# A change to a kernel

A Trainium2 kernel in raw Bass. Each change is traced through the code before it is run; then its result is given, and at the end why.

## The inputs

From the reference program:

~~~python
kernel_name = 'mk_pixart_resid_d2_seqx_r2_9dcc82'
~~~

The reference program's inputs, by name, type and shape:

~~~text
x: float32 [4, 2048, 512]
ctx_1024: float32 [4, 154, 512]
condB_tau: float32 [4]
fside_BxS2_0: float32 [4, 154]
L0_xcond_Wq: float32 [512, 512]
L0_xcond_bq: float32 [512]
L0_xcond_Wk: float32 [512, 512]
L0_xcond_bk: float32 [512]
L0_xcond_Wv: float32 [512, 512]
L0_xcond_bv: float32 [512]
L0_xcond_Wo: float32 [512, 512]
L0_xcond_bo: float32 [512]
L0_ffn_gate_weight: float32 [32, 512]
L0_ffn_gate_up_proj: float32 [32, 768, 512]
L0_ffn_down_proj: float32 [32, 512, 384]
L1_xcond_Wq: float32 [512, 512]
L1_xcond_bq: float32 [512]
L1_xcond_Wk: float32 [512, 512]
L1_xcond_bk: float32 [512]
L1_xcond_Wv: float32 [512, 512]
L1_xcond_bv: float32 [512]
L1_xcond_Wo: float32 [512, 512]
L1_xcond_bo: float32 [512]
L1_ffn_routing_token: float32 [512]
L1_ffn_light_gamma: float32 [512]
L1_ffn_light_w1: float32 [512, 256]
L1_ffn_light_b1: float32 [256]
L1_ffn_light_w2: float32 [256, 512]
L1_ffn_light_b2: float32 [512]
L1_ffn_heavy_gamma: float32 [512]
L1_ffn_heavy_w1: float32 [512, 2048]
L1_ffn_heavy_b1: float32 [2048]
L1_ffn_heavy_w2: float32 [2048, 512]
L1_ffn_heavy_b2: float32 [512]
~~~

## The kernel

This version passes the check below. Parts that the changes do not touch are left out, as marked.

~~~python
from contextlib import ExitStack
import math
import concourse.bass as bass
from concourse import mybir
F32 = mybir.dt.float32
F32R = mybir.dt.float32r
BF16 = mybir.dt.bfloat16
I32 = mybir.dt.int32
ALU = mybir.AluOpType
ACT = mybir.ActivationFunctionType
AX = mybir.AxisListType.X
P = 128
B, SEQ, D = 4, 2048, 512
NTOK = B * SEQ
# ... lines 15 to 21 left out
TG = 4
GTOK = TG * P
NG = NTOK // GTOK
NT = NTOK // P
E, F, CAP, TOPK = 32, 384, 512, 8
# ... lines 27 to 33 left out
XW = D + E
# ... lines 35 to 60 left out
def constants(nc, ctx, c):
    c["ident"] = ctx.enter_context(nc.sbuf_tensor("ident", [P, P], F32))
    c["ps"] = ctx.enter_context(nc.psum_tensor("ps", [P, 8, 512], F32))
    with ExitStack() as own:
# ... lines 65 to 67 left out
        def _(pool):
            pool.memset(c["ident"][:], 0.0).then_inc(s["zero"], 1)
            pool.wait_ge(s["zero"], 1)
            pool.affine_select(out=c["ident"][:], in_=c["ident"][:], compare_op=ALU.not_equal, fill=1.0,
                               base=0, pattern=[[-1, P]], channel_multiplier=1)
def reached(engine, sem, value):
    if not (isinstance(value, int) and value <= 0):
        engine.wait_ge(sem, value)
def context_view(c):
    return c["pr"][:].rearrange("p k h n -> p (k h n)").rearrange("p (k b n) -> p k b n", k=DC, b=B)
def kv_tables(nc, ctx, tag, c=None):
    def sb(name, shape, dt=F32):
        return ctx.enter_context(nc.sbuf_tensor(f"{tag}_{name}", shape, dt))
# ... lines 81 to 105 left out
        for at, rows_of in ((0, k["high"]), (DK, k["high"]), (2 * DK, k["low"])):
# ... lines 107 to 141 left out
def key_value_phase(nc, a, scr, c):
    with ExitStack() as ctx:
        def sb(name, shape, dt=F32):
            return ctx.enter_context(nc.sbuf_tensor(f"kv_{name}", shape, dt))
# ... lines 146 to 154 left out
        def _(sp):
# ... lines 156 to 162 left out
            for l in range(2):
                sp.dma_start(scr[f"vt{l}"].rearrange("b t d -> t b d"),
                             zero[:].unsqueeze(1).to_broadcast([TROWS, B, D])).then_inc(s["cleared"], 16)
# ... lines 166 to 189 left out
        def _(dve):
            dve.memset(zero[:], 0.0).then_inc(s["zeroed"], 1)
            dve.wait_ge(s["tau_in"], 32)
            dve.tensor_scalar(k["tau"][:], k["tau"][:], 1.0 / math.sqrt(DK), None, ALU.mult).then_inc(s["scaled"], 1)
            dve.wait_ge(s["scaled"], 1)
            for j in range(KV_JOBS):
                bank = j % 8
                if j == 8:
                    dve.wait_ge(s["delta_in"], 16)
                    dve.tensor_scalar(delta[:], delta[:], 1.0 / math.sqrt(DK), None, ALU.mult).then_inc(s["dscaled"], 1)
# ... lines 200 to 202 left out
                    dve.tensor_tensor(dlow[:], delta[:], dhigh[:].bitcast(F32), ALU.subtract).then_inc(s["dlow"], 1)
                    dve.wait_ge(s["wv_in"], 32)
                dve.wait_ge(s["matmul"], j + 1)
                if j < 8:
                    n, half = j % 4, j // 4
                    two = slice(2 * half, 2 * half + 2)
                    for b in (2 * half, 2 * half + 1):
                        dve.tensor_scalar(k["kf"][:, j % 2, b % 2, :], ps[:, bank, (b % 2) * KEYS:(b % 2 + 1) * KEYS],
                                          k["bk"][:, n:n + 1], k["tau"][:, b:b + 1], ALU.add, ALU.mult).then_inc(s["kf"], 1)
# ... lines 212 to 214 left out
                    op = dve.tensor_tensor(k["low"][:, two, n, :], k["kf"][:, j % 2],
                                           k["high"][:, two, n, :].bitcast(F32), ALU.subtract)
# ... lines 217 to 221 left out
def token_phase(nc, l, a, scr, c, x_in, x_rows):
    gate = l == 0
    with ExitStack() as ctx:
        def sb(name, shape, dt=F32):
            return ctx.enter_context(nc.sbuf_tensor(f"t{l}_{name}", shape, dt))
        def operands(name, shape):
            return [ctx.enter_context(nc.sbuf_tensor(f"t{l}_{name}_{part}", shape, F32R, align_bytes=OPERAND_ALIGN))
# ... lines 229 to 242 left out
        negmax, total, inv = (sb(n, [P, UNITS, HG]) for n in ("negmax", "total", "inv"))
        stat, mv = sb("stat", [P, 2, TG, 6]), sb("mv", [P, 2, TG, 2])
        ve, rstd = sb("ve", [P, 2, TG]), sb("rstd", [P, 2, TG])
        half, eps, tick = (sb(n, [P, TG]) for n in ("half", "eps", "tick"))
        z = sb("z", [P, TG, D if gate else XS])
        if gate:
            zT = sb("zT", [P, TG, D])
            wg = sb("wg", [P, DC, E])
            part = sb("part", [P, GTOK])
# ... lines 252 to 258 stand in the diff
            ssq, rn, score = sb("ssq", [P, TG]), sb("rn", [P, TG]), sb("score", [P, TG])
        ps = c["ps"]
        s = Sems(nc, ctx, f"t{l}",
                 "w_in wo_in wq_high wq_low wo_high wo_low k_in0 k_in1 k_in2 k_in3 v_in0 v_in1 v_in2 v_in3 x_first0 x_first1 x_first2 x_first3 x_in xbo_in ready ones x_stored z_stored "
                 "stacked0 stacked1 stacked2 stacked3 x_stats x_mv x_ve x_rstd xn xbo xnT_mm xnT_high xnT_low "
                 "q_mm q_out q_high q_low scored negmax shared exped inv normed p_mm pTm pTt pv oT_high oT_out proj resid "
                 "s_stats s_mv s_ve s_rstd xl z z_mm zT_dve zT_act side_mm top "
                 "others shifted shared_out picked stepped carried chosen summed inverted weighted w_stored "
                 "ssq ssq_c rn score dot part_mm part logit")
        block = ctx.enter_context(nc.Block())
# ... lines 269 to 275 left out
        PER = NG // B
        Q_NEXT, Q_OWN = {10: 0, 14: 1}, {0: 2, 2: 3}
        O_AT = {4: 0, 6: 1, 8: 2, 12: 3}
        V = (15, 24, 2, 7) if gate else (15, 23, 3, 6)
        X = (12, 14, 18, 20) if gate else (12, 16, 18, 20)
        Z = (3, 5, 8, 22)
        GP = 28
        GT = 30
        OL = (23, 30, 4, 9) if gate else (17, 27, 5, 9)
        RES = (12, 16, 20, 27)
# ... lines 286 to 292 stand in the diff
        SS = (14, 17, 24, 29) if gate else (13, 21, 28, 31)
        NZ = (0, 0, 1, 1) if gate else (3, 7, 10, 13)
        DOT = (15, 21, 22, 24)
        SSQ = 23
        SCO = 26
        PT = (11, 19, 28, 3) if gate else (11, 19, 27, 4)
        OO = (16, 26, 2, 7) if gate else (15, 24, 4, 7)
        QO = (24, 0, 2, 6) if gate else (22, 0, 3, 7)
        XT = (11, 14, 18, 19) if gate else (12, 16, 17, 20)
        ZA = (5, 24)
# ... lines 303 to 312 left out
        def turns(engine, body):
            def flagged(i, n, par, before, batch):
                body(i, par, 0 <= n - 2 < NG, 0 <= n - 1 < NG, 0 <= n < NG, n + 1 < NG, n + 2 < NG, before, batch)
            for n in (-1, 0, 1):
                flagged(n, n, n % 2, 0, 0)
            with engine.Fori(0, NG // PER - 1) as m:
                for r in range(PER):
                    flagged(PER * m + 2 + r, 2 + r, r % 2, m + (1 + r) // PER, m + (2 + r) // PER)
            for n in range(NG - 2, NG + 2):
                flagged(n, n, n % 2, (n - 1) // PER, n // PER)
        def unrolled(body):
            for n in range(-1, NG + 2):
                body(n, n % 2, 0 <= n - 2 < NG, 0 <= n - 1 < NG, 0 <= n < NG, n + 1 < NG, n + 2 < NG, (n - 1) // PER, n // PER)
        def x_bank(j, k):
            return FIRST[k] if isinstance(j, int) and j == 0 else T_BANK
        def last(j):
            return isinstance(j, int) and j == NG - 1
# ... lines 330 to 333 left out
        def z_of(j):
            return z if gate or j < NG - 1 else c["z_last"]
# ... lines 336 to 348 left out
        def _(sp):
# ... lines 350 to 374 left out
            def store_z(j):
# ... lines 376 to 378 left out
                elif j < NG - 1:
# ... lines 380 to 391 left out
            def store_weights(j):
                sp.wait_ge(s["weighted"], j + 1)
                sp.dma_start(rows(scr["xw"], j)[:, :, D:XW], weight[:]).then_inc(s["w_stored"], 16)
# ... lines 395 to 403 left out
            def first_layer(i, par, prev2, prev, cur, nxt, nxt2, before, batch):
                if i == NG:
                    sp.wait_ge(s["xnT_mm"], DC * NG)
                    sp.dma_start(x[:], a["WkT1"].rearrange("(k p) n -> p k n", p=P)).then_inc(c["key_weights_in"], 16)
                    sp.wait_ge(s["p_mm"], UNITS * NG)
# ... lines 409 to 468 left out
                if nxt and cur and (i + 1) % PER == 0:
                    load_keys(sp, i + 1, 2)
            unrolled(first_layer if gate else second_layer)
            sp.wait_ge(s["z_stored"], 16 * NG if gate else 16 * (NG - 1))
            sp.wait_ge(s["x_stored"], 16 * NG)
            if gate:
                store_weights(NG - 1)
                sp.wait_ge(s["w_stored"], 16 * NG)
        @block.gpsimd
# ... lines 478 to 484 stand in the diff
            def rstd_of(which, kind, n):
                pool.wait_ge(s[kind + "_mv"], TG * n + TG)
                pool.tensor_tensor(ve[:, which, :], mv[:, which, :, 1], eps[:], ALU.add).then_inc(s[kind + "_ve"], 1)
                pool.wait_ge(s[kind + "_ve"], n + 1)
                pool.tensor_tensor(rstd[:, which, :], ve[:, which, :], half[:],
                                   ALU.pow).then_inc(s[kind + "_rstd"], 1)
            def weight_low(w, raw, k, name):
                pool.tensor_tensor(w[1][:, k, :], raw[:, k, 0:D], w[0][:, k, :].bitcast(F32),
                                   ALU.subtract).then_inc(s[name], 1)
            def query_low(j, n):
# ... lines 495 to 500 stand in the diff
                pool.tensor_tensor(main, main, inv[:, v, :].unsqueeze(2).to_broadcast([P, HG, P]),
                                   ALU.mult).then_inc(s["normed"], 1)
                pool.tensor_tensor(tails[:, v % 4, :].rearrange("p (n h) -> p h n", h=HG), tail,
                                   inv[:, v, :].unsqueeze(2).to_broadcast([P, HG, KTAIL]),
                                   ALU.mult).then_inc(s["normed"], 1)
            def turn(i, par, prev2, prev, cur, nxt, nxt2, before, batch):
                if isinstance(i, int) and i == -1:
                    for k in range(DC):
                        if k == AHEAD:
# ... lines 510 to 520 left out
                for st in range(UNITS):
# ... lines 522 to 524 left out
                    for at in (2 * st, 2 * st + 1):
# ... lines 526 to 528 left out
                            if st == 0 and prev:
                                normalize(i - 1, UNITS - 1)
                        if at == RX and cur and nxt:
                            rstd_of(0, "x", i + 1)
                        if at == RS and prev:
                            rstd_of(1, "s", i - 1)
                        if at == RN and prev2 and not gate:
                            pool.wait_ge(s["ssq_c"], i - 1)
                            pool.tensor_tensor(rn[:], ssq[:], half[:], ALU.pow).then_inc(s["rn"], 1)
                        if at == QL[0] and nxt:
# ... lines 539 to 549 stand in the diff
                for t in tiles:
                    dve.bn_stats(stat[:, which, t, :], src[:, t, :]).then_inc(s[kind + "_stats"], 1)
                if TG - 1 not in tiles:
                    return
                dve.wait_ge(s[kind + "_stats"], TG * n + TG)
                dve.memset(tick[:], 0.0)
                for t in range(TG):
                    dve.bn_aggr(mv[:, which, t, :], stat[:, which, t, :]).then_inc(s[kind + "_mv"], 1)
            def normed(which, kind, n, src, dst, done, tiles):
                dve.wait_ge(s[kind + "_rstd"], n + 1)
                for t in tiles:
                    dve.tensor_scalar(dst[:, t, 0:D], src[:, t, :], mv[:, which, t, 0:1],
# ... lines 562 to 568 stand in the diff
                dve.tensor_reduce(negmax[:, u, :],
                                  flat[:, at:at + HG * APART].rearrange("p (h n) -> p h n", h=HG)[:, :, 0:KEYS],
                                  AX, ALU.max, negate=True).then_inc(s["negmax"], 1)
            def query_high(j, n):
                dve.wait_ge(s["q_out"], DC * j + n + 1)
                if n >= 2:
                    dve.wait_ge(s[f"stacked{n - 2}"], STACK * (j + 1))
                else:
                    reached(dve, s[f"stacked{n + 2}"], STACK * j)
                high_of(dve, qhigh[:, n % 2, :], qT[:, n % 2, :]).then_inc(s["q_high"], 1)
# ... lines 579 to 594 left out
            def x_low(j, k):
                dve.wait_ge(s["xnT_high"], DC * j + k + 1)
                dve.tensor_tensor(xnT[1][:, k, :], ps[:, x_bank(j, k), :], xnT[0][:, k, :].bitcast(F32),
                                  ALU.subtract).then_inc(s["xnT_low"], 1)
            def o_low(i, par, g):
                dve.wait_ge(s["oT_high"], GROUPS * i + g + 1)
                k = o_slot(par, g)
                dve.tensor_tensor(oT[1][:, k, :], ps[:, B_BANK, :], oT[0][:, k, :].bitcast(F32),
                                  ALU.subtract).then_inc(s["oT_out"], 1)
            def z_turned(j, k):
                dve.wait_ge(s["z_mm"], DC * j + k + 1)
                if k == 0:
                    reached(dve, s["part_mm"], j)
                dve.tensor_copy(zT[:, k, :], ps[:, z_bank(j, k), :]).then_inc(s["zT_dve"], 1)
            def logits(j):
                dve.wait_ge(s["side_mm"], j + 1)
                reached(dve, s["picked"], j)
                dve.tensor_reduce(logit[:], ps[:, T_BANK, :].rearrange("p (t k e) -> p t e k", k=DC, e=E),
                                  AX, ALU.add).then_inc(s["logit"], 1)
                dve.wait_ge(s["logit"], j + 2)
                dve.memset(tick[:], 0.0)
                for t in range(TG):
                    op = dve.max(top[:, t, :], logit[:, t, :])
                op.then_inc(s["top"], 1)
            def mark(j):
                dve.wait_ge(s["top"], j + 1)
# ... lines 621 to 649 stand in the diff
                                         scalar=0.0, op0=ALU.mult, op1=ALU.add,
                                         accum_out=score[:, t:t + 1]).then_inc(s["dot"], 1)
            def turn(i, par, prev2, prev, cur, nxt, nxt2, before, batch):
                j = i - 2
                if isinstance(i, int) and i == 0:
                    dve.wait_ge(s["w_in"], W_IN)
                for at in range(2 * UNITS):
                    st = at // 2
                    if at % 2:
                        if st < 3 and prev:
# ... lines 660 to 668 left out
                    if at in OL[:2] and cur:
                        o_low(i, par, OL.index(at))
                    if at in OL[2:] and prev:
                        o_low(i - 1, 1 - par, OL.index(at))
                    if at in RES and prev:
                        residual(i - 1, RES.index(at))
                    if at in XL and nxt:
                        x_low(i + 1, XL.index(at))
                    if at in ZD and gate and prev2:
                        z_turned(j, 2 * ZD.index(at))
                    if at == QH[0] and nxt:
                        query_high(i + 1, 0)
                        if not cur:
                            query_high(0, 1)
                    if at in QH[1:] and cur and (i, at) != (0, QH[1]):
                        query_high(i, QH.index(at))
# ... lines 685 to 691 stand in the diff
                        if at == SX[0] and cur:
                            dve.wait_ge(s["x_in"], 16 * (i + 1))
                        for t in range(TG):
                            if at == SX[t]:
                                if not cur:
                                    dve.wait_ge(c["x_first"][t] if gate else s[f"x_first{t}"], 16)
                                statistics(0, "x", i + 1, x, (t,))
                        for t in range(TG):
                            if at == NX[t]:
                                normed(0, "x", i + 1, x, x, "xn", (t,))
                    if at in SS and prev:
                        t = SS.index(at)
                        dve.wait_ge(s["resid"], TG * (i - 1) + t + 1)
                        statistics(1, "s", i - 1, xs, (t,))
                    if prev2:
                        if at == NZ[0]:
                            if gate or j < NG - 1:
# ... lines 709 to 714 left out
                    if prev2 and not gate:
                        if at in DOT:
                            t = DOT.index(at)
                            dve.wait_ge(s["xl"], TG * j + t + 1)
                            dot(j, t)
                        if at == SSQ:
                            dve.wait_ge(s["ssq"], TG * (i - 1))
                            dve.tensor_scalar(ssq[:], ssq[:], 1e-24, 1.0 / D, ALU.max, ALU.mult).then_inc(s["ssq_c"], 1)
                        if at == SCO:
                            dve.wait_ge(s["dot"], TG * (i - 1))
                            dve.tensor_copy(z_of(j)[:, :, D], score[:]).then_inc(s["score"], 1)
# ... lines 726 to 732 stand in the diff
            def query_out(j, n):
                act.wait_ge(s["q_mm"], DC * j + n + 1)
                reached(act, s["q_low"], DC * j + n - 1)
                act.activation(qT[:, n % 2, :], ps[:, A_BANK, :], ACT.Identity,
                               bias=bq[:, n:n + 1]).then_inc(s["q_out"], 1)
            def o_out(i, par, g):
                act.wait_ge(s["pv"], GROUPS * i + g + 1)
                reached(act, s["proj"], TG * (i - 1) if g < 2 else TG * i)
                act.copy(oT[0][:, o_slot(par, g), :], ps[:, B_BANK, :]).then_inc(s["oT_high"], 1)
# ... lines 742 to 765 left out
            def share_out(j):
                act.wait_ge(s["shifted"], j + 1)
                act.activation(share[:], share[:], ACT.Exp).then_inc(s["shared_out"], 1)
# ... lines 769 to 782 left out
            def turn(i, par, prev2, prev, cur, nxt, nxt2, before, batch):
# ... lines 784 to 790 left out
                for at in range(2 * UNITS):
# ... lines 792 to 805 left out
                    for v, later in zip(PA, PL):
                        if at == 2 * v + 7 + later and cur:
                            p_out(i, v)
                    if at in PT[:3] and cur:
                        p_tail_out(i, PT.index(at))
                    if at in OO[:2] and cur:
                        o_out(i, par, OO.index(at))
                    if at in OO[2:] and prev:
                        o_out(i - 1, 1 - par, OO.index(at))
# ... lines 815 to 825 left out
                    if at in QO[1:] and cur:
                        query_out(i, QO.index(at))
                    if at in XT and nxt:
                        x_turned(i + 1, XT.index(at))
                    if at in ZA and gate and prev2:
                        z_turned(j, 2 * ZA.index(at) + 1)
                    if at == PART and gate and prev2:
                        part_out(j)
                    if at == WEX and gate and 0 <= j - 1:
                        share_out(j - 1)
                    if at in SQ and not gate and prev2:
                        square(j, SQ.index(at))
# ... lines 838 to 843 left out
            unrolled(turn)
            if gate:
                share_out(NG - 1)
        @block.tensor
        def _(pe):
# ... lines 849 to 903 left out
            def project(j, par, t, chunks, cur, nxt):
                if 0 in chunks:
                    if t and last(j):
                        pe.wait_ge(s["exped"], UNITS * NG)
# ... lines 908 to 932 left out
            def z_turn(j, k, cur, nxt):
                if k == 0:
                    pe.wait_ge(s["z"], TG * (j + 1))
                    pe.wait_ge(s["logit"], j + 1)
# ... lines 937 to 949 left out
            def gate_parts(j):
                pe.wait_ge(s["zT_dve"], 2 * j + 2)
                pe.wait_ge(s["zT_act"], 2 * j + 2)
                for k in range(DC):
                    mm = pe.matmul(ps[k * E:(k + 1) * E, T_BANK, :], wg[:, k, :], zT[:, k, :],
# ... lines 955 to 961 left out
            def turn(i, par, prev2, prev, cur, nxt, nxt2, before, batch):
# ... lines 963 to 977 left out
                for at in range(2 * UNITS):
# ... lines 979 to 986 left out
                    if at in V[:2] and cur:
                        values(i, V.index(at), batch)
                    if at in V[2:] and prev:
                        values(i - 1, V.index(at), before)
                    if at in X and nxt:
                        x_turn(i + 1, X.index(at), prev2)
                    if at in Z and gate and prev2:
                        z_turn(i - 2, Z.index(at), cur, nxt)
# ... lines 995 to 1003 left out
            unrolled(turn)
LOOK = P + 4
EXPERT_SEMS = ("ready wgu_in wd_in idx put_idx gathered0 gathered1 scattered x_mm x_high xT weight gu_mm silu "
# ... lines 1007 to 1013 left out
        at = (n % 2) * LOOK
# ... lines 1015 to 1017 left out
def ranks(dve, c, s, m, bank):
# ... lines 1019 to 1023 left out
    dve.tensor_tensor(four(rel), four(c["slot_no"]), looked[:, :, :, P + 2], ALU.subtract).then_inc(s["rel"], 1)
    dve.tensor_tensor(four(off), four(c["slot_no"]), looked[:, :, :, P + 1], ALU.mult).then_inc(s["off"], 1)
    dve.wait_ge(s["rel"], m + 1)
    dve.tensor_tensor(four(rel), four(rel), looked[:, :, :, P + 3], ALU.subtract).then_inc(s["rel2"], 1)
# ... lines 1028 to 1030 left out
    dve.tensor_tensor(le[:].rearrange("p (b n) w -> p b n w", b=2), looked[:, :, :, 0:P],
                      four(rel).unsqueeze(3).to_broadcast([P, 2, 2, P]), ALU.is_le).then_inc(s["le"], 1)
# ... lines 1033 to 1039 left out
def split_gate_up(dve, c, s, e, q, k):
# ... lines 1041 to 1043 left out
    if k < DC - 1:
        dve.wait_ge(s["wgu_high"], DC * e + k + 1)
        dve.tensor_tensor(wgu[1][:, k, :], wgu_in[:, k, :], wgu[0][:, k, :].bitcast(F32),
                          ALU.subtract).then_inc(s["wgu_low"], 1)
def split_weights(dve, c, s, e, q, step):
    reached(dve, s["d_mm"], CC * (e - 1))
    if step == 0:
        split_gate_up(dve, c, s, e, q, 0)
        split_gate_up(dve, c, s, e, q, 1)
    elif step == 1:
# ... lines 1054 to 1059 left out
def low_weights(pool, c, s, e, q):
# ... lines 1061 to 1063 left out
    pool.tensor_tensor(wgu[1][:, DC - 1, :], c["wgu_in"][:, DC - 1, :],
                       wgu[0][:, DC - 1, :].bitcast(F32), ALU.subtract).then_inc(s["wgu_low"], 1)
    for f in range(FC):
        pool.wait_ge(s["wd_high"], FC * e + f + 1)
        pool.tensor_tensor(wd[1][:, f, :], c["wd_in"][:, f, :], wd[0][:, f, :].bitcast(F32),
                           ALU.subtract).then_inc(s["wd_low"], 1)
def stand(pool, c, q, n):
    pool.tensor_tensor(c["tick"][:, q, n:n + 1], c["one"][:], c["one"][:], ALU.add)
def gather(pool, scr, c, s, e, q, first, xe):
    if not first:
        pool.wait_ge(s["x_mm"], DC * (e - 1))
        pool.wait_ge(s["weight"], e - 1)
# ... lines 1076 to 1092 left out
def expert_slots_phase(nc, a, scr, c):
    BIG = 65536.0
    HB = 4
    with ExitStack() as ctx:
        def sb(name, shape, dt=F32):
            return ctx.enter_context(nc.sbuf_tensor(f"r_{name}", shape, dt))
# ... lines 1099 to 1103 left out
        whole = sb("whole", [NT + 1, E], I32)
        parts = sb("parts", [NT + 1, 2, E])
# ... lines 1106 to 1108 left out
        s = Sems(nc, ctx, "r", "wv_in tau_in tail scaled kf khigh matmul evacuated lowered valued stored "
                               "made step count_mm counted0 counted1 based parted "
# ... lines 1111 to 1135 left out
        def _(pool):
# ... lines 1137 to 1150 left out
            made(pool.affine_select(out=falls[:], in_=falls[:], compare_op=ALU.not_equal, fill=1.0, base=0,
                                    pattern=[[-1, NT + 1]], channel_multiplier=1))
            made(pool.affine_select(out=falls[:], in_=falls[:], compare_op=ALU.not_equal, fill=-1.0, base=1,
# ... lines 1154 to 1165 left out
            for j in range(8):
# ... lines 1167 to 1172 left out
                pool.tensor_tensor(k["low"][:, two, n, :], k["kf"][:, j % 4], k["high"][:, two, n, :].bitcast(F32),
                                   ALU.subtract).then_inc(s["lowered"], 1)
# ... lines 1175 to 1201 left out
        def _(dve):
            steps = [0]
            def link(op):
                steps[0] += 1
                op.then_inc(s["step"], 1)
                dve.wait_ge(s["step"], steps[0])
# ... lines 1208 to 1221 left out
            link(dve.tensor_copy(base[:], ps[0:NT + 1, HB, 0:E]))
# ... lines 1223 to 1225 left out
            dve.tensor_tensor(parts[:, 1, :], base[:], parts[:, 0, :], ALU.subtract).then_inc(s["parted"], 1)
            dve.wait_ge(s["falls_mm"], 1)
            dve.tensor_copy(table[:, :, P + 2:LOOK].rearrange("t e w -> t w e"),
                            ps[0:NT + 1, HB + 1, 0:2 * E].rearrange("t (w e) -> t w e", e=E)).then_inc(s["tabled"], 1)
# ... lines 1230 to 1245 left out
        def _(pe):
            pe.wait_ge(s["made"], TRI_MADE)
            for e in range(E):
                mm = pe.matmul(ps[0:NT, (HB + e // 4) % 8, (e % 4) * P:(e % 4 + 1) * P], c["step_up"][:, :, e], tri[:],
# ... lines 1250 to 1256 left out
            def bases_between(j):
                if j == 2:
# ... lines 1259 to 1261 left out
                    pe.matmul(ps[0:NT + 1, HB, 0:E], ramp_b[:], table[0:NT, :, P - 1], start=True,
                              stop=True).then_inc(s["based"], 1)
                if j == 4:
                    pe.wait_ge(s["parted"], 1)
                    pe.matmul(ps[0:NT + 1, HB + 1, 0:2 * E], falls[:], parts[:].rearrange("t w e -> t (w e)"), start=True,
# ... lines 1267 to 1277 left out
def expert_phase(nc, a, scr, c):
    with ExitStack() as ctx:
        def sb(name, shape, dt=F32):
            return ctx.enter_context(nc.sbuf_tensor(f"e_{name}", shape, dt))
        def operands(name, shape, q=""):
            return [ctx.enter_context(nc.sbuf_tensor(f"e_{name}_{part}{q}", shape, F32R, align_bytes=OPERAND_ALIGN))
# ... lines 1284 to 1289 left out
        weight = [sb(f"weight{q}", [P, CC]) for q in range(2)]
# ... lines 1291 to 1296 left out
        def turns(engine, body):
            body(0, True, False, (True, True))
            with engine.Fori(1, E // 2 - 2) as j:
                body(j, False, False, (True, True))
            body(E // 2 - 2, False, False, (True, False))
            body(E // 2 - 1, False, True, (False, False))
# ... lines 1303 to 1309 left out
        def _(sp):
            def turn(j, first, last, ahead):
# ... lines 1312 to 1314 left out
                else:
                    sp.wait_ge(s["x_mm"], DC * (E - 1))
                    sp.wait_ge(s["weight"], E - 1)
                    sp.dma_start(c["x_sum"][:], a["WqT1"].rearrange("(k p) n -> p k n", p=P)).then_inc(
                        c["second_wq_in"], 16)
            turns(sp, turn)
        @block.gpsimd
        def _(pool):
# ... lines 1323 to 1334 left out
            def turn(j, first, last, ahead):
# ... lines 1336 to 1343 left out
            turns(pool, turn)
            pool.wait_ge(s["scattered"], 16 * CC * E)
        @block.vector
        def _(dve):
            def transposed(e, q, chunks):
                for k in chunks:
# ... lines 1350 to 1352 left out
                    dve.tensor_tensor(xT[q][1][:, k, :], ps[:, 4 + k % 2, :], xT[q][0][:, k, :].bitcast(F32),
                                      ALU.subtract).then_inc(s["xT"], 1)
            def token_weights(e, q):
                dve.wait_ge(s[f"gathered{q}"], arrivals(e, q) * 16 * CC)
                dve.tensor_scalar(weight[q][:].unsqueeze(2), xe[q][:, :, bass.ds(D + e, 1)], 1.0, None,
                                  ALU.mult).then_inc(s["weight"], 1)
            transposed(0, 0, range(DC))
            token_weights(0, 0)
            def expert(e, q, first, last, ahead):
                for f in range(FC):
# ... lines 1363 to 1365 left out
                    dve.tensor_tensor(h[:], sig[:, (FC * q + f) % 2, :], ps[:, b + 1, :], ALU.mult).then_inc(s["h"], 1)
# ... lines 1367 to 1369 left out
                    dve.tensor_tensor(hT[1][:, f, :], h[:], hT[0][:, f, :].bitcast(F32),
                                      ALU.subtract).then_inc(s["hT"], 1)
# ... lines 1372 to 1383 left out
            def turn(j, first, last, ahead):
                expert(2 * j, 0, first, False, ahead[0])
                expert(2 * j + 1, 1, first, last, ahead[1])
            turns(dve, turn)
        @block.scalar
        def _(act):
            def expert(e, q, first, last):
# ... lines 1391 to 1396 left out
                act.wait_ge(s["weight"], e + 1)
                for n in range(CC):
                    act.wait_ge(s["d_mm"], CC * e + n + 1)
                    act.activation(y[q][:, n, :], ps[:, down_bank(q, n), :], ACT.Copy,
                                   scale=weight[q][:, n:n + 1]).then_inc(s["y"], 1)
            def turn(j, first, last, ahead):
                expert(2 * j, 0, first, False)
                expert(2 * j + 1, 1, first, last)
            turns(act, turn)
        @block.tensor
        def _(pe):
# ... lines 1408 to 1420 left out
            def expert(e, q, first, last, ahead):
                pe.wait_ge(s["wgu_low"], DC * e + DC)
                pe.wait_ge(s["xT"], DC * e + DC)
                for f in range(FC):
# ... lines 1425 to 1435 left out
                    if not last and f == 1:
                        pe.wait_ge(s["ranked"], min(e + 3, E) if isinstance(e, int) else e + 3)
# ... lines 1438 to 1459 left out
            def turn(j, first, last, ahead):
                expert(2 * j, 0, first, False, ahead[0])
                expert(2 * j + 1, 1, first, last, ahead[1])
            turns(pe, turn)
def mixed_phase(nc, a, scr, c, out):
    LC = LIGHT // P
    R = P // B
    C = SEQ // R
# ... lines 1468 to 1475 left out
    with ExitStack() as ctx:
        def sb(name, shape, dt=F32):
            return ctx.enter_context(nc.sbuf_tensor(f"l_{name}", shape, dt))
        def operands(name, shape):
            return [ctx.enter_context(nc.sbuf_tensor(f"l_{name}_{part}", shape, F32R, align_bytes=OPERAND_ALIGN))
# ... lines 1481 to 1490 left out
        top, smax, na, shift, above, part, cap, lse = (sb(n, [P, 1]) for n in ("top", "smax", "na", "shift", "above",
                                                                               "part", "cap", "lse"))
        ones, wide, wideT, share = sb("ones", [P, R]), sb("wide", [P, 1, R]), sb("wideT", [P, 1, R]), sb("share", [P, C])
        u, below, equal, run, sel, pos, plain = (sb(n, [P, C]) for n in ("u", "below", "equal", "run", "sel", "pos",
# ... lines 1495 to 1500 left out
        same, before = sb("same", [P, P]), sb("before", [P, R])
        prior = sb("prior", [P, R])
        pick = sb("pick", [P, B, P])
# ... lines 1504 to 1511 left out
        s = Sems(nc, ctx, "l", "w_in w1g w_high w_low z_in0 z_in1 xs_in0 xs_in1 z_mm z_high z_low h_mm h h_high hT "
                               "xb2 y_mm y stored "
                               "made flat_mm flat flat_out s_in step shifted exped capped logged "
# ... lines 1515 to 1520 left out
        def _(sp):
# ... lines 1522 to 1534 left out
            for n in range(1, NG):
# ... lines 1536 to 1538 left out
                if n == NG - 1:
# ... lines 1540 to 1553 left out
            sp.wait_ge(s["y"], TG * (NG - 1))
            sp.dma_start(rows(out, NG - 2), xs[0][:]).then_inc(s["stored"], 16)
            sp.wait_ge(s["y"], TG * NG)
            sp.dma_start(rows(out, NG - 1), xs[1][:]).then_inc(c["last_light_stored"], 16)
            sp.wait_ge(s["stored"], 16 * (NG - 1))
        @block.gpsimd
        def _(pool):
# ... lines 1561 to 1567 left out
            made(pool.memset(pick[:], 0.0))
            for b in range(B):
                made(pool.memset(same[R * b:R * (b + 1), R * b:R * (b + 1)], 1.0))
                made(pool.memset(batch[R * b:R * (b + 1), b:b + 1], 1.0))
                made(pool.memset(pick[R * b:R * b + 1, b, :], 1.0))
# ... lines 1573 to 1582 left out
            each = batch[:].unsqueeze(1).to_broadcast([P, C, B])
            made(pool.tensor_tensor(vals[:, :, 0:B], each, row[:].unsqueeze(2).to_broadcast([P, C, B]), ALU.mult))
            made(pool.tensor_tensor(vals[:, :, B:2 * B], each, col[:].unsqueeze(2).to_broadcast([P, C, B]), ALU.mult))
            assert n_made[0] == MADE
            pool.wait_ge(s["w_in"], W_IN)
            for n in range(NG):
# ... lines 1589 to 1592 left out
            pool.wait_ge(s["xb2"], TG * NG)
# ... lines 1594 to 1601 left out
        def _(dve):
            steps = [0]
            def link(op):
                steps[0] += 1
                op.then_inc(s["step"], 1)
            def linked():
                dve.wait_ge(s["step"], steps[0])
            def over_rows(columns, out, op=ALU.add):
                linked()
                return dve.tensor_reduce(out, columns.unsqueeze(2).to_broadcast([P, columns.shape[1], R]), AX, op,
                                         apply_transpose=True)
            def shifted(i):
# ... lines 1614 to 1618 left out
                dve.tensor_scalar(sbv[:], sco[:], shift[:], CLIP, ALU.subtract, ALU.min).then_inc(s["shifted"], 1)
                yield
                dve.tensor_scalar(above[:], na[:], shift[:], CLIP, ALU.subtract, ALU.min).then_inc(s["shifted"], 1)
                yield
            def routing():
                dve.wait_ge(s["s_in"], 16)
                link(dve.tensor_reduce(top[:], sco[:], AX, ALU.max))
                yield
                link(over_rows(top[:], smax[:], ALU.max))
                yield
                yield from shifted(0)
                for i in range(ROUNDS):
                    dve.wait_ge(s["exped"], 2 * i + 2)
                    for n in range(SIZES[i]):
# ... lines 1633 to 1635 left out
                        else:
                            link(dve.scalar_tensor_tensor(kept[:], share[:], cap[:], ex[:], ALU.mult, ALU.min,
# ... lines 1638 to 1648 left out
                    if i + 1 < ROUNDS:
                        yield from shifted(i + 1)
                dve.wait_ge(s["na"], ROUNDS)
                link(dve.tensor_scalar(u[:], sco[:], na[:], -1.0, ALU.subtract, ALU.mult))
# ... lines 1653 to 1657 left out
                for i in range(STEPS):
                    linked()
                    link(dve.tensor_tensor(lower[:], u[:].unsqueeze(1).to_broadcast([P, WAYS - 1, C]),
                                           cand[:, 1:WAYS].bitcast(F32).unsqueeze(2).to_broadcast([P, WAYS - 1, C]),
# ... lines 1662 to 1669 left out
                    link(dve.scalar_tensor_tensor(kind[:], total[:], float(ROUTED), cand[:].bitcast(F32), ALU.is_lt,
                                                  ALU.mult))
# ... lines 1672 to 1675 left out
                    if i + 1 < STEPS:
                        linked()
                        link(dve.tensor_tensor(cand[:], edge[:].bitcast(I32).to_broadcast([P, WAYS]),
# ... lines 1679 to 1688 left out
                link(dve.tensor_scalar(need[:], got1[:], -1.0, float(ROUTED), ALU.mult, ALU.add))
                yield
                link(dve.tensor_tensor_scan(run[:], plain[:], equal[:], 0.0, ALU.mult, ALU.add))
                yield
                for last in range(2):
                    linked()
                    link(dve.tensor_scalar(wide[:, 0, :], ones[:], run[:, C - 1:C], None, ALU.mult))
# ... lines 1696 to 1700 left out
                    link(dve.tensor_tensor(prior[:], wideT[:, 0, :], before[:], ALU.mult))
# ... lines 1702 to 1706 left out
                    if not last:
                        link(dve.tensor_scalar(sel[:], run[:], pre[:], need[:], ALU.add, ALU.is_le))
                        yield
                        linked()
                        link(dve.tensor_tensor(sel[:], sel[:], equal[:], ALU.mult))
                        yield
                        linked()
                        link(dve.tensor_tensor(sel[:], sel[:], below[:], ALU.add))
                        yield
                        linked()
                        link(dve.tensor_tensor_scan(run[:], plain[:], sel[:], 0.0, ALU.mult, ALU.add))
# ... lines 1718 to 1721 left out
                link(dve.tensor_tensor(pos[:], pos[:], sel[:], ALU.mult))
# ... lines 1723 to 1727 left out
                link(dve.tensor_tensor(past[:], pos[:].unsqueeze(2).to_broadcast([P, C, CC + 1]),
                                       tile_edge[:].unsqueeze(1).to_broadcast([P, C, CC + 1]), ALU.is_ge))
                yield
                linked()
                link(dve.tensor_tensor(tile_hot[:], past[:, :, 0:CC], past[:, :, 1:CC + 1], ALU.subtract))
# ... lines 1733 to 1736 left out
                link(dve.scalar_tensor_tensor(pos[:], tile_no[:], -float(P), pos[:], ALU.mult, ALU.add))
                yield
                for half in range(2):
                    r = slice(half * C // 2, (half + 1) * C // 2)
                    dve.tensor_tensor(spread[:, r], vals[:, r].unsqueeze(3).to_broadcast([P, C // 2, 2 * B, CC]),
                                      tile_hot[:, r].unsqueeze(2).to_broadcast([P, C // 2, 2 * B, CC]),
                                      ALU.mult).then_inc(s["spread"], 1)
# ... lines 1744 to 1747 left out
                for j in range(0, C, PART):
                    dve.tensor_tensor(hot[:, j:j + PART, :], lane[:].unsqueeze(1).to_broadcast([P, PART, P]),
                                      pos[:, j:j + PART].unsqueeze(2).to_broadcast([P, PART, P]),
# ... lines 1751 to 1756 left out
                link(dve.scalar_tensor_tensor(rows_f[:], got[:, 0:B, :], float(C), rows_f[:], ALU.mult, ALU.add))
# ... lines 1758 to 1768 left out
            link(dve.memset(share[:], 1.0 / EFF_K))
# ... lines 1770 to 1780 left out
            for k in range(DC):
                dve.tensor_scalar(w1_in[:, k, :], w1_in[:, k, :], gam[:, k:k + 1], None,
                                  ALU.mult).then_inc(s["w1g"], 1)
# ... lines 1784 to 1786 left out
            dve.tensor_tensor(w1[1][:], w1_in[:], w1[0][:].bitcast(F32), ALU.subtract).then_inc(s["w_low"], 1)
            def z_low(n, k):
                if n == NG:
                    return
                dve.wait_ge(s["z_high"], DC * n + k + 1)
                dve.tensor_tensor(zT[1][:, k, :], ps[:, (DC * n + k) % 3, :], zT[0][:, k, :].bitcast(F32),
                                  ALU.subtract).then_inc(s["z_low"], 1)
            def split_h(n, f):
                dve.wait_ge(s["h_high"], LC * n + f + 1)
                dve.tensor_tensor(hT[1][:, f, :], h[:, f, :], hT[0][:, f, :].bitcast(F32),
                                  ALU.subtract).then_inc(s["hT"], 1)
# ... lines 1798 to 1808 left out
            dve.tensor_tensor(w2[1][:], w2_in[:], w2[0][:].bitcast(F32), ALU.subtract).then_inc(s["w_low"], 1)
# ... lines 1810 to 1819 left out
            for n in range(NG):
# ... lines 1821 to 1844 left out
        def _(act):
# ... lines 1846 to 1850 left out
            def exponentials(i):
                act.wait_ge(s["shifted"], 2 * i + 2)
# ... lines 1853 to 1862 left out
            for n in range(NG):
# ... lines 1864 to 1870 left out
                if n + 1 < NG:
# ... lines 1872 to 1878 left out
        def _(pe):
            pe.transpose(ps[0:NT, SIDE, 0:P], c["scores"][:], c["ident"][:]).then_inc(s["flat_mm"], 1)
            def z_turn(n, k):
                if n == NG:
# ... lines 1883 to 1924 left out
            for n in range(NG):
# ... lines 1926 to 1939 left out
                if n == ROUNDS:
# ... lines 1941 to 1943 left out
                    for b in range(B):
                        mm = pe.matmul(ps[:, SIDE, b:b + 1], pick[:, b, :], na[:], start=True, stop=True)
                    mm.then_inc(s["na_mm"], 1)
def heavy_phase(nc, a, scr, c, out):
    RING = 3
    with ExitStack() as ctx:
        def sb(name, shape, dt=F32):
            return ctx.enter_context(nc.sbuf_tensor(f"h_{name}", shape, dt))
# ... lines 1952 to 1970 left out
        def _(pool):
# ... lines 1972 to 1980 left out
            def low(m):
                f = m % HC
                pool.wait_ge(s["w_high"], 2 * m + 1)
                pool.tensor_tensor(w1[1][:, m % RING], c["hw1"][:, :, f * P:(f + 1) * P],
                                   w1[0][:, m % RING].bitcast(F32), ALU.subtract).then_inc(s["w1"], 1)
# ... lines 1986 to 2006 left out
        def turns(engine, body):
            for b in range(B):
                body(b, b // 2, b % 2)
        @block.vector
        def _(dve):
            dve.wait_ge(c["hw_in"], 16 * (3 + 2 * DC))
            def split_weights(n):
# ... lines 2014 to 2018 left out
                dve.tensor_tensor(w2[1][:, n % RING, :], c["hw2"][:, f, :], w2[0][:, n % RING, :].bitcast(F32),
                                  ALU.subtract).then_inc(s["w2"], 1)
            def transposed(b, k):
                dve.wait_ge(s["x_mm"], DC * b + k + 1)
                reached(dve, s["xT"], DC * b + k)
                dve.tensor_scalar(xg[:], ps[:, 6 + k % 2, :], c["hgam"][:, k:k + 1], None,
                                  ALU.mult).then_inc(s["xg"], 1)
# ... lines 2026 to 2028 left out
                dve.tensor_tensor(xT[b % 2][1][:, k, :], xg[:], xT[b % 2][0][:, k, :].bitcast(F32),
                                  ALU.subtract).then_inc(s["xT"], 1)
            def biased(b, tiles):
                for n in tiles:
                    dve.wait_ge(s["yb"], CC * b + n + 1)
                    dve.scalar_tensor_tensor(y[b % 2][:, n, :], c["hb2"][:], one[:, b % 2, n:n + 1], y[b % 2][:, n, :],
                                             ALU.mult, ALU.add).then_inc(s["y"], 1)
# ... lines 2036 to 2039 left out
            def batch(b, j, q):
                gathered(dve, b)
                dve.tensor_scalar(val[:, q], xh[q][:, :, D], c["na"][:, b:b + 1], 0.0, ALU.subtract,
                                  ALU.min).then_inc(s["val"], 1)
                dve.wait_ge(s["ex"], b + 1)
                dve.tensor_scalar(rest[:, q], ex[:, q], -1.0, 1.0, ALU.mult, ALU.add).then_inc(s["rest"], 1)
                dve.wait_ge(s["rest"], b + 1)
                dve.tensor_tensor(one[:, q], ex[:, q], rest[:, q], ALU.add).then_inc(s["one"], 1)
                for f in range(HC):
# ... lines 2049 to 2053 left out
                    dve.tensor_tensor(hT[1][:, f % 2, :], h[:, f % 2, :], hT[0][:, f % 2, :].bitcast(F32),
                                      ALU.subtract).then_inc(s["hT"], 1)
# ... lines 2056 to 2061 left out
            turns(dve, batch)
            biased(B - 1, range(CC))
        @block.scalar
        def _(act):
# ... lines 2066 to 2084 left out
            turns(act, batch)
            scaled(B - 1)
        @block.tensor
        def _(pe):
# ... lines 2089 to 2128 left out
            turns(pe, batch)
def build(nc, a, out):
# ... lines 2131 to 2139 left out
    with ExitStack() as ctx:
# ... lines 2141 to 2146 left out
        with ExitStack() as part:
            def keep(name, shape, dt=F32):
                c[name] = part.enter_context(nc.sbuf_tensor(f"c_{name}", shape, dt))
            keep("expert_rows", [P, E * CC], I32)
            with ExitStack() as gating:
                c["step_up"] = gating.enter_context(nc.sbuf_tensor("c_step_up", [P, NT, E], BF16))
# ... lines 2153 to 2161 left out
                for name, shape, dt in (("table", [NT + 1, E, LOOK], BF16), ("base", [NT + 1, E], F32),
# ... lines 2163 to 2200 left out
def kernel(**inputs):
# ... lines 2202 to 2206 left out
    host = {
# ... lines 2208 to 2212 left out
        "gate_upT": turned(inputs["L0_ffn_gate_up_proj"]).reshape(E * D, 2 * F),
        "downT": turned(inputs["L0_ffn_down_proj"]).reshape(E * F, D),
# ... lines 2215 to 2233 left out
~~~

## The check

Each version is built for the chip and then run in the instruction-level simulator with its race detector on. The run must end, and the outputs must be finite and agree with the reference within bounds. A version can fail by a data race, a semaphore race, a deadlock, NaN or inf, wrong values, a read of memory that it has not written, or a refusal by the build. The simulator fills memory that was never written with NaN and refuses most reads of bytes that still belong to an earlier tile. The race detector takes semaphore waits and drains, with what follows from them, as order. Queue order serves between TensorE's matmuls and transposes, except in the row-tile case below; on another engine it does not order a compute instruction's write after an earlier compute instruction's read, whatever the distance. It also counts as data races, when nothing orders them, two engines on one PSUM bank and 32-partition quadrant, reads included; two matmuls from different row tiles of one tiling mode into one bank and quadrant; and two Pool instructions in which different Q7 cores both read or both write the same 16 partitions, the cores being counted from each operand's start partition. A wait on an engine's compute instruction covers its earlier compute instructions. Most reads of SBUF or PSUM bytes last written under another tensor's name are refused, padding included.

## Change 1, to the kernel above

~~~diff
--- before.py
+++ after.py
@@ -252,7 +252,7 @@
             logit, top = sb("logit", [P, TG, E]), sb("top", [P, TG, TOPK])
             others, share = sb("others", [P, TG, E]), sb("share", [P, TG, E])
             weight, wsum = sb("weight", [P, TG, E]), sb("wsum", [P, TG])
-            sel = sb("sel", [P, 1 + TG, E], BF16)
+            sel = sb("sel", [P, 1 + TG, E])
         else:
             rt = sb("rt", [P, D])
             junk, junk2 = sb("junk", [P, D]), sb("junk2", [P, D])
@@ -286,7 +286,7 @@
         XL = (14, 15, 19, 22) if gate else (15, 18, 19, 21)
         ZD = (4, 11)
         QH = (25, 1, 10, 15) if gate else (23, 2, 8, 15)
-        LOG, WTS, WEX = 31, (8, 13, 18, 26), 15
+        LOG, WTS, WPL, WEX = 31, (9, 26), (10, 17, 30), 15
         LOWEST = -2.0 ** 127
         SX = (0, 1, 1, 5) if gate else (0, 1, 3, 4)
         NX = (7, 7, 7, 7) if gate else (6, 7, 8, 11)
@@ -478,7 +478,9 @@
         def _(pool):
             pool.memset(half[:], -0.5).then_inc(s["ready"], 1)
             pool.memset(eps[:], EPS).then_inc(s["ready"], 1)
-            if not gate:
+            if gate:
+                pool.memset(sel[:, 0, :], 0.0).then_inc(s["stepped"], 1)
+            else:
                 pool.memset(z[:, :, D:XS], 0.0).then_inc(s["ready"], 1)
                 pool.memset(c["z_last"][:, :, D:XS], 0.0).then_inc(s["ready"], 1)
             pool.wait_ge(s["ready"], 2 if gate else 4)
@@ -495,6 +497,25 @@
                 pool.wait_ge(s["q_high"], DC * j + n + 1)
                 pool.tensor_tensor(qlow[:, n % 2, :], qT[:, n % 2, :], qhigh[:, n % 2, :].bitcast(F32),
                                    ALU.subtract).then_inc(s["q_low"], 1)
+            def pick(j):
+                pool.wait_ge(s["top"], j + 1)
+                pool.tensor_tensor(share[:], logit[:], top[:, :, 0].unsqueeze(2).to_broadcast([P, TG, E]),
+                                  ALU.subtract).then_inc(s["shifted"], 1)
+                pool.wait_ge(s["others"], j + 1)
+                pool.tensor_tensor(sel[:, 1:1 + TG, :], others[:], logit[:], ALU.not_equal).then_inc(s["picked"], 1)
+            def step(j):
+                pool.wait_ge(s["picked"], j + 1)
+                pool.tensor_tensor(c["step_up"][:, TG * j:TG * j + TG, :], sel[:, 1:1 + TG, :], sel[:, 0:TG, :],
+                                  ALU.subtract).then_inc(s["stepped"], 1)
+                pool.wait_ge(s["shared_out"], j + 1)
+                pool.tensor_tensor(share[:], share[:], sel[:, 1:1 + TG, :], ALU.mult).then_inc(s["chosen"], 1)
+                pool.wait_ge(s["stepped"], j + 2)
+                pool.tensor_copy(sel[:, 0, :], sel[:, TG, :]).then_inc(s["carried"], 1)
+            def weights(j):
+                pool.wait_ge(s["inverted"], j + 1)
+                reached(pool, s["w_stored"], 16 * j)
+                pool.tensor_tensor(weight[:], share[:], wsum[:].unsqueeze(2).to_broadcast([P, TG, E]),
+                                   ALU.mult).then_inc(s["weighted"], 1)
             def normalize(i, v):
                 reached(pool, s["inv"], UNITS * i + v + 1)
                 main, tail = pr[:, v % 4, :, 0:P], pr[:, v % 4, :, P:KEYS]
@@ -539,11 +560,18 @@
                             query_low(i + 1, 0)
                         if at in QL[1:] and cur:
                             query_low(i, QL.index(at))
+                        if gate and at in WPL and 0 <= i - 3:
+                            (pick, step, weights)[WPL.index(at)](i - 3)
                         if at in XB and prev:
                             t = XB.index(at)
                             pool.wait_ge(s["xbo_in"], 16 * i)
                             pool.tensor_tensor(xbo[:, t, :], xbo[:, t, :], bo[:], ALU.add).then_inc(s["xbo"], 1)
-            turns(pool, turn)
+            if gate:
+                unrolled(turn)
+                for piece in (pick, step, weights):
+                    piece(NG - 1)
+            else:
+                turns(pool, turn)
         @block.vector
         def _(dve):
             def statistics(which, kind, n, src, tiles):
@@ -562,7 +590,6 @@
                                       rstd[:, which, t:t + 1], ALU.subtract, ALU.mult).then_inc(s[done], 1)
             if gate:
                 dve.memset(tick[:], 0.0).then_inc(s["logit"], 1)
-                dve.memset(sel[:, 0, :], 0.0).then_inc(s["stepped"], 1)
             def maximum(i, u):
                 dve.wait_ge(s["scored"], UNITS * i + u + 1)
                 at = BASE[u % 2]
@@ -621,29 +648,11 @@
                 for t in range(TG):
                     op = dve.match_replace(others[:, t, :], top[:, t, :], logit[:, t, :], LOWEST)
                 op.then_inc(s["others"], 1)
-            def pick(j):
-                dve.wait_ge(s["top"], j + 1)
-                dve.tensor_tensor(share[:], logit[:], top[:, :, 0].unsqueeze(2).to_broadcast([P, TG, E]),
-                                  ALU.subtract).then_inc(s["shifted"], 1)
-                dve.wait_ge(s["others"], j + 1)
-                dve.tensor_tensor(sel[:, 1:1 + TG, :], others[:], logit[:], ALU.not_equal).then_inc(s["picked"], 1)
-            def step(j):
-                dve.wait_ge(s["picked"], j + 1)
-                dve.tensor_tensor(c["step_up"][:, TG * j:TG * j + TG, :], sel[:, 1:1 + TG, :], sel[:, 0:TG, :],
-                                  ALU.subtract).then_inc(s["stepped"], 1)
-                dve.wait_ge(s["shared_out"], j + 1)
-                dve.tensor_tensor(share[:], share[:], sel[:, 1:1 + TG, :], ALU.mult).then_inc(s["chosen"], 1)
-                dve.wait_ge(s["stepped"], j + 2)
-                dve.tensor_copy(sel[:, 0, :], sel[:, TG, :]).then_inc(s["carried"], 1)
-            def weights(j):
+            def inverse_sums(j):
                 dve.wait_ge(s["chosen"], j + 1)
                 dve.tensor_reduce(wsum[:], share[:], AX, ALU.add).then_inc(s["summed"], 1)
                 dve.wait_ge(s["summed"], j + 1)
                 dve.reciprocal(wsum[:], wsum[:]).then_inc(s["inverted"], 1)
-                dve.wait_ge(s["inverted"], j + 1)
-                reached(dve, s["w_stored"], 16 * j)
-                dve.tensor_tensor(weight[:], share[:], wsum[:].unsqueeze(2).to_broadcast([P, TG, E]),
-                                  ALU.mult).then_inc(s["weighted"], 1)
             def dot(j, t):
                 reached(dve, s["dot"], TG * j + t)
                 dve.tensor_tensor_reduce(out=junk[:], in0=z_of(j)[:, t, 0:D], in1=rt[:], scale=1.0,
@@ -685,7 +694,7 @@
                     if at == LOG and gate and prev2:
                         logits(j)
                     if gate and 0 <= j - 1:
-                        for when, piece in zip(WTS, (mark, pick, step, weights)):
+                        for when, piece in zip(WTS, (mark, inverse_sums)):
                             if at == when:
                                 piece(j - 1)
                     if nxt:
@@ -726,7 +735,7 @@
                             dve.tensor_copy(c["scores"][:, bass.ds(j * TG, TG)], score[:])
             unrolled(turn)
             if gate:
-                for piece in (mark, pick, step, weights):
+                for piece in (mark, inverse_sums):
                     piece(NG - 1)
         @block.scalar
         def _(act):
~~~

### Trace

1. Hunks, in order.
 - `sel` goes from BF16 to F32, [P, 5, 32].
 - `WTS` shrinks to (9, 26) and `WPL` = (10, 17, 30) appears.
 - Pool now zeroes `sel[:, 0, :]` with `stepped` +1.
 - `pick`, `step` and `weights` become Pool functions over `share`, `sel`, `c["step_up"]`, `weight`, `wsum`, `logit`, `top` and `others`.
 - Pool's turn calls them for group i-3. The gate case uses `unrolled(turn)`, then the three pieces for NG-1.
 - DVE loses its `sel` memset and the three functions. It keeps `mark` and gains `inverse_sums` (`summed`, `inverted`), also in the tail.

2. Space and legality. `sel` grows from 160*2 = 320 to 160*4 = 640 bytes per partition, a small growth. Every operand moved to Pool is an SBUF tensor: `logit`, `top`, `others`, `share`, `sel`, `wsum`, `weight`, `step_up`. No PSUM operand moved; the PSUM read of `logits` remains on DVE. Values 0 and 1 in F32, and their differences written to BF16, are exact. All operands start at partition 0, so each Q7 core touches its own 16 partitions.

3. Indices. NTOK = 8192 and GTOK = 512, so NG = 16. With `unrolled`, i runs from -1 to 17. Pool calls pieces for i = 3..17, groups 0..14, then group 15 in the tail. On DVE, j = i-2 and the pieces take j-1 = i-3, with the tail at 15. The two sides match. `step_up[:, TG*j:TG*j+TG]` ends at 64 = NT, within its shape.

4. Could the new split deadlock? In turn i, DVE `mark` runs at 9 and Pool `pick` at 10 waits for `others`. ACT `share_out` at 15 waits for `shifted`. Pool `step` at 17 waits for `shared_out`. DVE `inverse_sums` at 26 waits for `chosen`, and Pool `weights` at 30 waits for `inverted`. DVE `logits` at 31 waits for `picked` >= j, given by `pick(j-1)` at 10 of the same turn. The order is consistent. In the tail DVE first does `mark(15)`, then waits for `chosen` 16; ACT's final `share_out(NG - 1)` waits only for `shifted` 16. No cycle appears in the printed lines.

5. Is `sel[:, 0, :]` written before `step(0)` reads it? The memset is Pool's, with `stepped` = 1. `step(0)` waits for `picked` >= 1, an own later instruction, and that covers the memset. `step(0)`'s first operation makes `stepped` 2, so the copy's wait for j+2 = 2 orders its write after the read of slot 0. For j = 1, the wait for `picked` >= 2 covers `carried` of group 0. These accesses are closed.

6. Cross-engine reuse on DVE.
 - `logits(j)` overwrites `logit` and `top` after `picked` >= j. The `pick(j-1)` operation that raises it is the last reader, and its subtraction comes earlier. Closed.
 - `mark(j)` overwrites `others` behind `logits(j)`. Closed by the same wait.
 - `inverse_sums(j)` overwrites `wsum` after `chosen` >= j+1. That Pool operation follows `weights(j-1)`, the earlier reader. Closed.
 - `weights(j)` overwrites `weight` after `w_stored` >= 16*j. Closed against the DMA reads.

7. Same-engine reuse on Pool. `pick(j)` begins with `pool.wait_ge(s["top"], j + 1)` and then writes `share[:]`. The earlier reader is `weights(j-1)`, whose `tensor_tensor(weight[:], share[:], ...)` raises `weighted` to j. Does anything make Pool wait for that operation before the new write? Queue order is not enough under the check on Pool. The Trainium skill's GPSIMD reference also says that completion gates what waits on the semaphore, and does not hold back the next Pool instruction.

8. Middle trip, i = 7. `weights(4)` is issued at 30, and `pick(5)` at 10 of turn 8. Between them can stand `rstd_of(0, "x", ...)`, which waits for `x_ve`, an own later operation. `RX` is in a left-out line; `SX` ending at 5 and `NX` = 7 suggest a place before 10. Steady turns may therefore be covered, and the verdict does not rest on them.

9. Last trip. In turn i = 17, `prev2` alone is true (15 < 16; 16 < 16 fails). Pool's printed RX, RS, QL and XB branches need `cur`, `nxt` or `prev`, so none runs. At 30, Pool issues `weights(14)`: it waits for `inverted` >= 15 and `w_stored` >= 224, then reads `share` and sets `weighted` 15. Position 31 has no printed Pool work for this turn. The tail calls `pick(15)`, which waits for `top` >= 16 and writes `share`.

10. Could `top` >= 16 imply `weighted` >= 15 through another engine? `top` 16 comes from DVE `logits(15)` at 31 of turn 17. Its waits are `side_mm` >= 16, `picked` >= 15 and the own `logit` >= 17. `picked` 15 is set in `pick(14)`, at position 10, before `weights(14)`. Earlier, `inverse_sums(14)` waits for `chosen` 15, also before `weights(14)`. `side_mm` follows `z`, `zT_dve` and `zT_act`, the transposed tokens of group 15. The printed consumer of `weighted` is SP's `store_weights`, and its `w_stored` is next waited for by Pool only in `weights(15)`, after the write. Nothing printed leads from `weights(14)` back to `pick(15)`.

11. Did the old code have this gap? There `weights(14)` ran on DVE at 26, and `logits(15)` at 31 issued its reduction and then executed `dve.wait_ge(s["logit"], j + 2)`. That own-engine wait covered `weights(14)` before `pick(15)` wrote `share`. The wait stayed on DVE while the reader and writer moved away.

12. A companion place: `step(14)` ends with `tensor_copy(sel[:, 0, :], sel[:, TG, :])`, raising `carried` to 15 at 17 of turn 17. `pick(15)` writes `sel[:, 1:5, :]`, including the slot that copy reads, after `others` >= 16. `inverted` 15 follows `chosen` 15, which precedes the copy, and `others` comes from DVE alone. No printed wait covers the copy either.

13. Weighing: shapes, values, first writes and progress all hold. The write of `share` in `pick(15)` after the read in `weights(14)` has no completion wait in between, on any schedule, and `sel` has the same gap. The forecast is that the race detector reports a same-engine write after read on Pool before any wrong value would show.

Verdict before the run: it fails with a data race (chance of passing: 8 in 100).

### Result

The version was refused by the build.

~~~text
AssertionError: tensor_tensor on nc.gpsimd: not_equal with in0 dt.float32, in1 dt.float32 and out dt.float32 has no Pool-engine datapath: with a floating-point out the Pool engine runs only pow, or add, subtract and mult on floating-point inputs (neuron-cc: NCC_IBIR766 "the Pool engine only supports pow/add/subtract/mult for float TensorTensor", or NCC_IXCG966 / NCC_IXCG083 when in0 is a 32- or 64-bit integer); use nc.vector.tensor_tensor
  line 570, in _: unrolled(turn)
  line 325, in unrolled: body(n, n % 2, 0 <= n - 2 < NG, 0 <= n - 1 < NG, 0 <= n < NG, n + 1 < NG, n + 2 < NG, (n - 1) // PER, n // PER)
  line 564, in turn: (pick, step, weights)[WPL.index(at)](i - 3)
  line 505, in pick: pool.tensor_tensor(sel[:, 1:1 + TG, :], others[:], logit[:], ALU.not_equal).then_inc(s["picked"], 1)
~~~

## Trying a fix

The message refuses a `tensor_tensor` with `not_equal` on `nc.gpsimd` for float32 inputs and output: for a `tensor_tensor` with a floating-point output Pool has pow, add, subtract and mult only. `unrolled(turn)` reaches `pick(0)` at i = 3, and change 1 moved that comparison from DVE. Its other moved operations are subtract, mult, a copy or a memset. The repair returns only the comparison to DVE, after `match_replace` in `mark`. `picked` then no longer reports Pool's work: `logits` must also wait for `shifted`, the comparison for `carried` before rewriting `sel[:, 1:5]`, and `step(0)` for the memset's `stepped` 1. The `carried` wait also closes step 12's gap. For step 7's gap, `pick(j)` needs `weighted` >= j before it overwrites `share`; placed there, it serves every turn and the tail.

~~~diff
--- before.py
+++ after.py
@@ -500,10 +500,10 @@
             def pick(j):
                 pool.wait_ge(s["top"], j + 1)
+                reached(pool, s["weighted"], j)
                 pool.tensor_tensor(share[:], logit[:], top[:, :, 0].unsqueeze(2).to_broadcast([P, TG, E]),
                                   ALU.subtract).then_inc(s["shifted"], 1)
-                pool.wait_ge(s["others"], j + 1)
-                pool.tensor_tensor(sel[:, 1:1 + TG, :], others[:], logit[:], ALU.not_equal).then_inc(s["picked"], 1)
             def step(j):
                 pool.wait_ge(s["picked"], j + 1)
+                pool.wait_ge(s["stepped"], j + 1)
                 pool.tensor_tensor(c["step_up"][:, TG * j:TG * j + TG, :], sel[:, 1:1 + TG, :], sel[:, 0:TG, :],
                                   ALU.subtract).then_inc(s["stepped"], 1)
@@ -637,4 +637,5 @@
                 dve.wait_ge(s["side_mm"], j + 1)
                 reached(dve, s["picked"], j)
+                reached(dve, s["shifted"], j)
                 dve.tensor_reduce(logit[:], ps[:, T_BANK, :].rearrange("p (t k e) -> p t e k", k=DC, e=E),
                                   AX, ALU.add).then_inc(s["logit"], 1)
@@ -649,4 +650,7 @@
                     op = dve.match_replace(others[:, t, :], top[:, t, :], logit[:, t, :], LOWEST)
                 op.then_inc(s["others"], 1)
+                dve.wait_ge(s["others"], j + 1)
+                reached(dve, s["carried"], j)
+                dve.tensor_tensor(sel[:, 1:1 + TG, :], others[:], logit[:], ALU.not_equal).then_inc(s["picked"], 1)
             def inverse_sums(j):
                 dve.wait_ge(s["chosen"], j + 1)
~~~

Pool keeps only supported arithmetic, and every new reuse of `logit`, `top`, `share` and `sel` across the two engines has a completion wait. `mark(j)` waits for `carried` j, given in the previous turn; `logits(j)` waits for `shifted` j, given by `pick(j-1)` at 10 of the same turn. Neither closes a cycle in printed lines. What remains is a left-out Pool or SP line that the fully unrolled turns or the later `weighted` could upset, and SBUF space; both look minor. Chance of passing: 84 in 100.

The patched version passed the check.

The run confirms the patched version under the check; it was not run on a chip, and no hunk was tested alone. The patch cures the fault, giving up Pool's comparison. In the text of the try, "`logits` must also wait for `shifted`" and "`step(0)` for the memset's `stepped` 1" overstate: `inverse_sums(j - 1)` already waits for `chosen`, and `rstd_of` in earlier turns waits for a later Pool operation, `x_ve`. Both waits are redundant, harmless.

## Why change 1 failed

The rule comes from the message: on Pool, a `tensor_tensor` with a floating-point output may be `pow`, or add, subtract or mult on floating-point inputs. A comparison is outside that set, whatever its waits. Before the change the comparison stood on DVE.

The trace's races have their own rule: on Pool, queue order does not put a write after an earlier read. Before the change, reader and writer were both on DVE, and DVE's wait for its own `logit` stood between `weights(j-1)` and `pick(j)`.

On a chip. The build refuses this version, so no program exists and nothing reaches a chip.

The trace in hindsight. Step 2 went wrong. Under "Space and legality" it checked memories, start partitions and exactness of values, but never the ALU operation against the engine and dtypes, and so passed `ALU.not_equal` with F32 operands. The printed code gave a warning: the Pool `tensor_tensor` calls of the passing kernel use add, subtract, mult and pow, while the comparisons `is_le` and `is_ge` stand on `dve`. Pool's `compare_op=ALU.not_equal` belongs to `affine_select`, another instruction, and proves nothing for `tensor_tensor`.

Steps 7, 9, 10 and 12 named missing waits, after `weights(14)` and after the copy in `step(14)`. The build stopped first, so no run showed those races. The patched version has neither: it adds `reached(pool, s["weighted"], j)` before the write of `share`, and writes `sel` on DVE behind `carried`. The ranking in step 13 put a race ahead of a build refusal that it had not excluded.

To carry over. When elementwise work moves from the Vector engine to Pool, check each `tensor_tensor` for its ALU operation together with its input and output dtypes before tracing any order. A comparison with a floating-point output is refused there, even where `affine_select` on Pool takes the same comparison.
